# A change to a kernel

A Trainium2 kernel in raw Bass for eight cores. Each change is traced through the code before it is run; then its result is given, and at the end why.

## The inputs

From the reference program:

~~~python
kernel_name = 'mk_early_fusion_d1_tok_img4096_r4_9874d1'
~~~

The reference program's inputs, by name, type and shape, before any split over the cores:

~~~text
x: float32 [16, 128, 64, 2]
txt: float32 [16, 128, 1024]
L0_tok_log_dt: float32 [128]
L0_tok_B: float32 [128, 64, 2]
L0_tok_inv_A_real: float32 [128, 64]
L0_tok_A_imag: float32 [128, 64]
L0_attn_Win: float32 [128, 1024]
L0_attn_bin: float32 [128]
L0_attn_ln1_w: float32 [4, 128]
L0_attn_ln1_b: float32 [4, 128]
L0_attn_phz_re: float32 [4, 128]
L0_attn_phz_im: float32 [4, 128]
L0_attn_lc_re: float32 [4, 128]
L0_attn_lc_im: float32 [4, 128]
L0_attn_sc_lin: float32 [4, 128]
L0_attn_ln2_w: float32 [4, 128]
L0_attn_ln2_b: float32 [4, 128]
L0_attn_W1: float32 [4, 512, 128]
L0_attn_b1: float32 [4, 512]
L0_attn_W2: float32 [4, 128, 512]
L0_attn_b2: float32 [4, 128]
L0_attn_lnl_w: float32 [128]
L0_attn_lnl_b: float32 [128]
L0_attn_Wout: float32 [1024, 128]
L0_attn_bout: float32 [1024]
L0_ffn_gate_w: float32 [8, 1024]
L0_ffn_base_w: float32 [1024, 1024]
L0_ffn_base_b: float32 [1024]
L0_ffn_lora_A: float32 [8, 16, 1024]
L0_ffn_lora_B: float32 [8, 1024, 16]
~~~

## The kernel

This version passes the check below. Parts that the changes do not touch are left out, as marked.

~~~python
from contextlib import ExitStack
import numpy as np
import concourse.bass as bass
from concourse import mybir
F32 = mybir.dt.float32
F32R = mybir.dt.float32r
U32 = mybir.dt.uint32
ALU = mybir.AluOpType
ACT = mybir.ActivationFunctionType
AX = mybir.AxisListType
P = 128
CORES = 8
ALL_BATCH = 16
BATCH = ALL_BATCH // CORES
SEQ = 256
TOK = 128
VOC = 1024
KC = VOC // P
STATES = 64
DIM = 128
DFF = 512
FC = DFF // P
DEPTH = 4
# ... lines 24 to 26 left out
TILES = 2 * BATCH
# ... lines 28 to 30 left out
H_CHUNK = 32
H_BLOCK = 8
# ... lines 33 to 38 left out
CA = BATCH * KC
# ... lines 40 to 52 left out
AG = ER + EXPERTS
HALF = 512
HALVES = VOC // HALF
WF_BASE, WF_AG = 0, KC * VOC
WF_OUT = WF_AG + KC * AG
# ... lines 58 to 64 stand in the diff
assert BATCH == 2
FIRST_ITEMS = [0, BATCH]
LATE_TEXT, LATE_TOKENS = 1, BATCH + 1
def place(hc, i):
    t = TILE_OF[i]
    return hc[:, t // 2, t % 2]
RING = 2
EARLY, EARLY_LAYERS = 8, 1
def double(eng, step, rot, products, layers, m, end):
# ... lines 74 to 93 left out
def made(n, ring=RING):
    return n + (1 + ring)
def half(h):
    return slice(h * HALF, (h + 1) * HALF)
def half_made(n, h, ring=RING):
    return made(HALVES * n + h, HALVES * ring)
def free(n):
    return n + 1
def both_free(n):
    return HALVES * free(n)
def build(nc, log_dt, tok_a, tok_c, txt, win_n, bin_, vecs, b1, w1_t, w2_n, experts, row_bias, out):
    with ExitStack() as whole:
        def sb(ctx, name, shape, dt=F32):
            return ctx.enter_context(nc.sbuf_tensor(name, shape, dt))
        def psum(ctx, name, shape, dt=F32):
            return ctx.enter_context(nc.psum_tensor(name, shape, dt))
        def sem(ctx, name):
            return ctx.enter_context(nc.semaphore(name))
        hc = sb(whole, "hc", [P, BATCH, SEQ // P, DIM])
        row = sb(whole, "row", [P, TILES, VOC])
        ident = sb(whole, "ident", [P, P])
        center = sb(whole, "center", [P, P])
        center_sc = sb(whole, "center_sc", [P, DEPTH, P])
        minus_half = sb(whole, "minus_half", [P, 4])
        vec = sb(whole, "vec", [P, DEPTH, N_VEC])
        b1_sb = sb(whole, "b1_sb", [P, DEPTH, FC])
        w1 = sb(whole, "w1", [P, DEPTH, DFF])
        bin_row = sb(whole, "bin_row", [P, DIM])
        rot = sb(whole, "rot", [P, 2, DEPTH, SEQ])
        rotation_products = sb(whole, "rotation_products", [P, 4, P])
        rate = sb(whole, "rate", [P, DEPTH])
        kT = sb(whole, "kT", [P, CA, TOK])
# ... lines 126 to 141 stand in the diff
        c_in_sb = sb(ctx, "c_in_sb", [P, 2, TOK, BATCH])
        both = sb(ctx, "both", [P, 2, TOK, BATCH])
        pair = sb(ctx, "pair", [P, 2, TOK])
        g1 = sb(ctx, "g1", [P, TOK, BATCH])
        g2 = sb(ctx, "g2", [P, TOK, BATCH])
        small = sb(ctx, "small", [P, 20, TOK])
        half = sb(ctx, "half", [P, DEPTH])
        ph = sb(ctx, "ph", [P, 5, DEPTH])
# ... lines 150 to 161 left out
        n2 = sb(ctx, "n2", [P, H_CHUNK, NB0])
        x = sb(ctx, "xs", [P, RING_BLOCKS, H_BLOCK, BATCH, NA])
        y = sb(ctx, "ys", [P, RING_BLOCKS, 2, H_BLOCK, NB1, NB0])
# ... lines 165 to 171 stand in the diff
        level_ps = psum(ctx, "level_ps", [P, 2 * 512])
        y_ps = psum(ctx, "y1_ps", [P, 512])
        k_bank = [psum(ctx, f"k_ps{k}", [P, 512]) for k in range(2)]
# ... lines 175 to 178 left out
        w_re = level_ps[:, 0:H_CHUNK * (NA + NB1)].rearrange("p (h j) -> p h j", j=NA + NB1)
        x_ps = level_ps[:, H_CHUNK * (NA + NB1):].rearrange("p (h b a) -> p h b a", h=H_BLOCK, b=BATCH)
        first_ps = level_ps[:, 0:512].rearrange("p (k h b) -> p k h b", k=2, b=BATCH)
# ... lines 182 to 259 left out
        def _(pool):
# ... lines 261 to 294 left out
            def tables(q):
                at = slice(q * H_CHUNK, (q + 1) * H_CHUNK)
# ... lines 297 to 305 left out
            def expand_y(n):
                lo = n % PER_CHUNK * H_BLOCK
                hs = slice(lo, lo + H_BLOCK)
# ... lines 309 to 313 left out
            def expand_x(n):
                lo = n % PER_CHUNK * H_BLOCK
                hs, at = slice(lo, lo + H_BLOCK), slice(n * H_BLOCK, (n + 1) * H_BLOCK)
# ... lines 317 to 361 left out
        def _(dve):
# ... lines 363 to 480 left out
            def row_stats(i):
                for k in range(2):
                    if i < BATCH:
                        dve.wait_ge(text_in[i], 16)
                        of = row[:, TILE_OF[i], k * 512:(k + 1) * 512]
                    else:
                        dve.wait_ge(rows_turned, k + 1)
                        of = rows_bank[k].rearrange("p c l -> p (c l)")
                    dve.bn_stats(stats[:, i, k], of).then_inc(stats_made, 1)
                dve.wait_ge(stats_made, 2 * i + 2)
                dve.bn_aggr(mv[:, i], stats[:, i].rearrange("p a b -> p (a b)")).then_inc(mv_made, 1)
# ... lines 492 to 521 left out
        def _(act):
# ... lines 523 to 554 left out
            def move_tokens(g):
                lo, heads = GROUPS[g]
                at = slice(lo, lo + heads)
# ... lines 558 to 609 left out
        def _(pe):
            def expand(n):
# ... lines 612 to 624 left out
                for h in range(0, H_BLOCK, 2):
                    heads = min(4, H_BLOCK - h)
                    to = k_bank[g % 2][:, (first + h) * BATCH * NA:(first + h + heads) * BATCH * NA]
                    for part in range(2):
                        mm = pe.matmul(to, y[:, r, part, h:h + 2].rearrange("p h b c -> p (h b c)"),
                                       x[:, r, h:h + heads].rearrange("p h b a -> p (h b a)"), start=(part == 0), stop=(part == 1))
                mm.then_inc(k_done, 1)
            def project(i):
# ... lines 633 to 638 left out
                for c in range(KC):
                    rows = xT[:, i, c] if i < BATCH else kT[:, (i - BATCH) * KC + c]
                    mm = pe.matmul(proj_bank[i], rows, winc[:, c], start=(c == 0), stop=(c == KC - 1))
                mm.then_inc(proj_done, 1)
            def center_weights():
                pe.wait_ge(center_made, 1)
                pe.wait_ge(win_centered, 1)
                for k, bank in enumerate(winc_bank):
                    for c in range(4):
                        at = slice((4 * k + c) * P, (4 * k + c + 1) * P)
                        mm = pe.matmul(bank[:, c], win[:, at], center[:], start=True, stop=True)
                    mm.then_inc(winc_done, 1)
            def center_bin():
                pe.wait_ge(xT_moved, 2 * BATCH)
                pe.matmul(bin_ps, bin_sb[:].to_broadcast([P, P]), center[:], start=True, stop=True).then_inc(bin_done, 1)
            def turn_text(k):
                b, part = divmod(k, 2)
# ... lines 656 to 658 left out
                for c in range(4):
                    mm = pe.transpose(text_bank[k][:, c], row[:, 2 * b + 1, (4 * part + c) * P:(4 * part + c + 1) * P], ident[:])
                mm.then_inc(text_turned, 1)
# ... lines 662 to 674 left out
            for k in range(2):
                for c in range(4):
                    mm = pe.transpose(rows_bank[k][:, c], kT[:, 4 * k + c], ident[:])
# ... lines 678 to 684 stand in the diff
        CH = SEQ // P
        UNITS = DEPTH * BATCH
        PIECES = LOADS * SPLITS
        GROUP = 4
        assert PIECES == GROUP * (UNITS - 2)
        squares = [buf(f"squares{n}", [P, CH, P]) for n in (1, 2)]
        var = [buf(f"var{n}", [P, CH]) for n in (1, 2)]
        rstd = [buf(f"l_rstd{n}", [P, CH]) for n in (1, 2)]
        xn = [buf(f"xn{n}", [P, CH, P]) for n in (1, 2)]
        w2c = buf("w2c", [P, DEPTH, FC, DIM])
# ... lines 695 to 720 stand in the diff
        top_at = buf("top_at", [P, EXPERTS], U32)
        top_at_f = buf("top_at_f", [P, 2])
        gap = buf("gap", [P, 1])
        ratio = buf("ratio", [P, 1])
        share = buf("share", [P, 2])
        picked = buf("picked", [P, 2, EXPERTS])
        weight = buf("weight", [P, EXPERTS])
        number = buf("number", [P, EXPERTS])
        low = conv_im[:, 0:ER]
        low_hi = buf("low_hi", [P, P], F32R)
        low_lo = buf("low_lo", [P, P], F32R)
        banks = psum(ctx, "banks", [P, 8, 512])
        pair = lambda b: banks[:, b:b + 2].rearrange("p b v -> p (b v)")
# ... lines 734 to 742 stand in the diff
        r_ps = pair(6)
        late_proj_ps = banks[:, 5, 0:P]
        late_rows_ps = [banks[:, b] for b in (6, 7)]
        weights_ps = [banks[:, 6 + k % 2].rearrange("p (c d) -> p c d", d=DIM) for k in range(1 + DEPTH)]
        def t_ps(k, u):
            if u < UNITS - 1:
                return banks[:, 1 if k else 2, 0:SEQ]
            if k:
                return banks[:, 4, SEQ:2 * SEQ] if u == UNITS - 1 else None
            return banks[:, 2, 0:SEQ] if u == UNITS - 1 else banks[:, 0 if u == UNITS else 3, SEQ:2 * SEQ]
# ... lines 753 to 755 left out
        late_aggregated = sem(ctx, "late_aggregated")
# ... lines 757 to 760 left out
        weights_done = sem(ctx, "weights_done")
        weights_made = sem(ctx, "weights_made")
        centered = [sem(ctx, f"centered{n}") for n in (1, 2)]
        var_made = [sem(ctx, f"lvar_made{n}") for n in (1, 2)]
        rstd_made = [sem(ctx, f"lrstd_made{n}") for n in (1, 2)]
        xn_made = [sem(ctx, f"xn_made{n}") for n in (1, 2)]
        turned = [sem(ctx, f"turned{n}") for n in (1, 2)]
        y_made = sem(ctx, "y_made")
# ... lines 769 to 775 stand in the diff
        s_made = sem(ctx, "s_made")
        load_in = [sem(ctx, f"load_in{r}") for r in range(LOAD_RING)]
        rot_steps = sem(ctx, "rot_steps")
# ... lines 779 to 781 left out
        hi_made = sem(ctx, "hi_made")
        lo_made = sem(ctx, "lo_made")
        lo_dve_made = sem(ctx, "lo_dve_made")
        z_made = sem(ctx, "experts_z_made")
        z_hi_made = sem(ctx, "experts_z_hi_made")
        z_lo_made = sem(ctx, "experts_z_lo_made")
        row_b_made = sem(ctx, "experts_row_b_made")
        y_done = sem(ctx, "experts_y_done")
        h2_made = sem(ctx, "experts_h2_made")
        h2_b_made = sem(ctx, "experts_h2_b_made")
        r_counted = sem(ctx, "experts_r_counted")
# ... lines 793 to 799 stand in the diff
        ag_done = sem(ctx, "experts_ag_done")
        ag_base_done = sem(ctx, "experts_ag_base_done")
        weight_made = sem(ctx, "experts_weight_made")
        ag_half_made = sem(ctx, "experts_ag_half_made")
        ag_added = sem(ctx, "experts_ag_added")
        gate_steps = sem(ctx, "experts_gate_steps")
        ratio_made = sem(ctx, "experts_ratio_made")
        low_made = sem(ctx, "experts_low_made")
        low_turned = sem(ctx, "experts_low_turned")
        low_hi_made = sem(ctx, "experts_low_hi_made")
        low_lo_made = sem(ctx, "experts_low_lo_made")
        r_done = sem(ctx, "experts_r_done")
# ... lines 812 to 818 stand in the diff
        def halves(i):
# ... lines 820 to 828 stand in the diff
                slot(t, t % RING, min(2, TILES - 1 - t))
        def carry(eng):
# ... lines 831 to 848 stand in the diff
                    sp.wait_ge(result_made, half_made(t, h))
                    sp.dma_start(out[t // 2, (t % 2) * P:(t % 2 + 1) * P, half(h)], row[:, t, half(h)]).then_inc(stored, 16)
            sp.wait_ge(stored, 16 * TILES * HALVES)
        @block.gpsimd
        def _(pool):
            pool.iota(number[:], pattern=[[1, EXPERTS]], base=0, channel_multiplier=0,
                      allow_small_or_imprecise_dtypes=True).then_inc(x_constants, 1)
            def row_rstd(k, u):
# ... lines 857 to 859 left out
                pool.tensor_tensor(rstd[k][:], var[k][:], minus_half[:, 0:CH], ALU.pow).then_inc(rstd_made[k], 1)
            def split_low(n):
                raw, at = piece(n)
                pool.wait_ge(hi_made, n + 1)
                pool.tensor_tensor(wf[:, 1, at], raw, wf[:, 0, at].bitcast(F32), ALU.subtract).then_inc(lo_made, 1)
            def late_row_rstd():
                pool.wait_ge(late_ve_made, 1)
                pool.tensor_tensor(late_rstd[:], late_ve[:], minus_half[:, 0:1], ALU.pow).then_inc(late_rstd_made, 1)
            def biased_row(t):
# ... lines 869 to 878 stand in the diff
                    row_part(t + 1)
            pool.memset(eps_part[:], (EPS / DIM) ** 0.5).then_inc(eps_made, 1)
            count = [0]
# ... lines 882 to 886 left out
            late = {0: [(slice(EARLY_LAYERS, DEPTH), EARLY, 16), (slice(EARLY_LAYERS, DEPTH), 16, 32)],
                    1: [(slice(EARLY_LAYERS, DEPTH), 32, 64), (slice(1, 2), 64, SEQ)],
# ... lines 889 to 891 left out
            for i in range(UNITS):
                one, two = halves(i)
# ... lines 894 to 897 left out
                if not first_leads(i):
                    row_rstd(0, one)
                for n, (layers, have, want) in enumerate(late.get(i, [])):
                    double(pool, step, rot, rotation_products, layers, have, want)
                    pool.sem_inc(late_rotations, 1)
                    if i == 0 and n == 0:
                        late_row_rstd()
                if i >= 2:
# ... lines 906 to 919 stand in the diff
            slots(pool, slot)
        @block.vector
        def _(dve):
# ... lines 923 to 928 left out
            def normalize(k, u):
                dve.wait_ge(rstd_made[k], u + 1)
                if u > 0:
                    dve.wait_ge(turned[k], u)
                dve.tensor_tensor(xn[k][:], c_ps[u % BATCH], rstd[k][:].unsqueeze(2).to_broadcast([P, CH, P]), ALU.mult).then_inc(xn_made[k], 1)
            def split_low(n):
                raw, at = piece(n)
                dve.wait_ge(hi_made, n + 1)
                dve.tensor_tensor(wf[:, 1, at], raw, wf[:, 0, at].bitcast(F32), ALU.subtract).then_inc(lo_dve_made, 1)
            def copy_first(u):
                dve.wait_ge(var_made[0], u + 1)
                dve.wait_ge(centered[0], u + 1)
                dve.tensor_copy(hc[:, u % BATCH], c_ps[u % BATCH]).then_inc(copied[0], 1)
            def copy_second(u):
                dve.wait_ge(var_made[1], u + 1)
                dve.wait_ge(centered[1], u + 1)
                if u == 0:
                    dve.wait_ge(weights_made, 1)
                dve.tensor_tensor(hc[:, u % BATCH], c_ps[u % BATCH], b2_row[:, u // BATCH].unsqueeze(1).to_broadcast([P, CH, P]),
                                  ALU.add).then_inc(copied[1], 1)
            def late_row_stats():
                for h in range(HALVES):
                    dve.wait_ge(late_rows_turned, h + 1)
# ... lines 952 to 958 stand in the diff
                dve.wait_ge(late_projected, 1)
                dve.wait_ge(late_rstd_made, 1)
                dve.scalar_tensor_tensor(place(hc, LATE_TOKENS), late_proj_ps, late_rstd[:], bin_row[:], ALU.mult, ALU.add
                                         ).then_inc(late_items_made, 1)
            def gate_pick(t):
                g = t * GATE_STEPS
                dve.wait_ge(ag_done, made(t, 1))
                dve.wait_ge(low_made, free(t))
                dve.tensor_copy(ag[:], ag_ps[:, 1]).then_inc(ag_half_made, 1)
                dve.wait_ge(ag_half_made, t + 1)
                dve.tensor_tensor(ag[:], ag_ps[:, 0], ag[:], ALU.add).then_inc(ag_added, 1)
                dve.wait_ge(ag_added, made(t, 1))
# ... lines 971 to 977 stand in the diff
                dve.wait_ge(gate_steps, g + 4)
                for k in range(2):
                    dve.tensor_scalar(picked[:, k], number[:], top_at_f[:, k:k + 1], None, ALU.is_equal).then_inc(gate_steps, 1)
            def gate_weigh(t):
                g = t * GATE_STEPS
                dve.wait_ge(ratio_made, t + 1)
                dve.tensor_scalar(share[:, 0:1], ratio[:], -1.0, 1.0, ALU.mult, ALU.add).then_inc(gate_steps, 1)
                dve.tensor_scalar(share[:, 1:2], ratio[:], 1.0, None, ALU.add).then_inc(gate_steps, 1)
                dve.wait_ge(gate_steps, g + 7)
                dve.tensor_scalar(weight[:], picked[:, 0], share[:, 0:1], None, ALU.mult).then_inc(gate_steps, 1)
            def low_rank(t):
                g = t * GATE_STEPS
                dve.wait_ge(gate_steps, g + 9)
                dve.scalar_tensor_tensor(weight[:], picked[:, 1], share[:, 1:2], weight[:], ALU.mult, ALU.add).then_inc(weight_made, 1)
                dve.wait_ge(weight_made, t + 1)
                dve.wait_ge(low_turned, t + 1)
                dve.tensor_tensor(low.rearrange("p (e r) -> p e r", e=EXPERTS), ag[:, 0:ER].rearrange("p (e r) -> p e r", e=EXPERTS),
                                  weight[:].unsqueeze(2).to_broadcast([P, EXPERTS, RANK]), ALU.mult).then_inc(low_made, 1)
            def finish(t, p):
# ... lines 997 to 1026 stand in the diff
                    dve.tensor_tensor(x_lo[:, p, half(h)], x_ps[:, half(h)], x_hi[:, p, half(h)].bitcast(F32), ALU.subtract
                                      ).then_inc(x_lo_made, 1)
            def low_low(t):
                dve.wait_ge(low_hi_made, t + 1)
                dve.tensor_tensor(low_lo[:], low_ps, low_hi[:].bitcast(F32), ALU.subtract).then_inc(low_lo_made, 1)
            def slot(t, p, after):
                gate_pick(t)
# ... lines 1034 to 1047 stand in the diff
                double_one(dve, step, rot, rotated, l, SEQ // 4, SEQ)
            for i in range(UNITS):
                one, two = halves(i)
                if first_leads(i):
                    if one >= BATCH:
                        copy_first(one)
                    normalize(0, one)
# ... lines 1055 to 1068 left out
                dve.wait_ge(y_made, one + 1)
                if two is not None:
                    dve.wait_ge(y2_made, two + 1)
                dve.tensor_tensor(turned_y, y.unsqueeze(1).to_broadcast([P, 2, SEQ]), rot[:, :, l], ALU.mult).then_inc(turned_y_made, 1)
                if i == 0:
                    late_row_moments()
                for part in range(2):
                    dve.wait_ge(turned_y_made, one + 1)
                    dve.tensor_tensor_scan(gain[:, part], rate[:, l:l + 1].to_broadcast([P, SEQ]), turned_y[:, part],
# ... lines 1078 to 1091 stand in the diff
            dve.sem_inc(result_made, HALVES * RING)
            dve.wait_ge(x_constants, 1)
# ... lines 1094 to 1106 stand in the diff
            def variance(k, u):
                act.wait_ge(centered[k], u + 1)
                if u > 0:
                    act.wait_ge(rstd_made[k], u)
                for c in range(CH):
                    ins = act.activation(squares[k][:, c], c_ps[u % BATCH][:, c], ACT.Square, scale=DIM ** -0.5,
                                         bias=eps_part[:], accum_out=var[k][:, c:c + 1])
                ins.then_inc(var_made[k], 1)
            def split_high(n):
                load, k = divmod(n, SPLITS)
                raw, at = piece(n)
                if k == 0:
                    act.wait_ge(load_in[load % LOAD_RING], 16 * (load // LOAD_RING + 1))
                act.activation(wf[:, 0, at], raw, ACT.Copy).then_inc(hi_made, 1)
            def move_weights(k):
                act.wait_ge(weights_done, k + 1)
                dst = b2_row[:] if k == 0 else w2c[:, k - 1]
                act.activation(dst, weights_ps[k], ACT.Copy).then_inc(weights_made, 1)
            def scaled_second(u):
# ... lines 1126 to 1129 left out
                act.activation(y2[:], t_ps(1, u), ACT.Identity, bias=vec[:, l, LN2_B:LN2_B + 1],
                               scale=vec[:, l, LN2_W:LN2_W + 1]).then_inc(y2_made, 1)
            def hidden_silu(u):
                l = u // BATCH
                for j in range(FC):
                    act.wait_ge(m_done, FC * u + j + 1)
                    if u > 0:
                        act.wait_ge(centered[0], BATCH + u)
                    act.activation(s[:, j], m_ps[j], ACT.Silu, bias=b1_sb[:, l, j:j + 1]).then_inc(s_made, 1)
            def ahead_z(t):
                u = UNITS + t // 2
                act.wait_ge(turned[0], u + 1)
                act.wait_ge(centered[1], UNITS)
                if t >= RING:
                    act.wait_ge(z_lo_made, t - RING + 1)
                act.activation(z[:, t % RING], t_ps(0, u)[:, (t % 2) * P:(t % 2 + 1) * P], ACT.Identity, bias=vec[:, 0, LNL_B:LNL_B + 1],
                               scale=vec[:, 0, LNL_W:LNL_W + 1]).then_inc(z_made, 1)
            def ahead_z_hi(t):
                act.wait_ge(z_made, t + 1)
                if t >= RING:
                    act.wait_ge(y_done, both_free(t - 1))
                act.activation(z_hi[:, t % RING], z[:, t % RING], ACT.Copy).then_inc(z_hi_made, 1)
            def ahead_x(t, p):
                act.wait_ge(ag_base_done, free(t))
# ... lines 1154 to 1159 stand in the diff
                    ahead_z(3)
                    ahead_z_hi(2)
                act.wait_ge(gate_steps, t * GATE_STEPS + 2)
                act.activation(ratio[:], gap[:], ACT.Tanh, scale=0.5).then_inc(ratio_made, 1)
                act.wait_ge(low_turned, made(t, 1))
                act.wait_ge(r_done, both_free(t))
                act.activation(low_hi[:], low_ps, ACT.Copy).then_inc(low_hi_made, 1)
                if t == 0:
# ... lines 1168 to 1173 stand in the diff
                one, two = halves(i)
                if first_leads(i):
                    variance(0, one)
                if two is not None:
                    variance(1, two)
                if not first_leads(i):
                    variance(0, one)
                if i == 0:
                    for h in range(HALVES):
                        act.wait_ge(late_counted, h + 1)
                        act.activation(row[:, TILE_OF[LATE_TOKENS], half(h)], late_rows_ps[h], ACT.Copy).then_inc(late_rows_moved, 1)
                if 1 <= i <= 2:
# ... lines 1186 to 1198 stand in the diff
                    scaled_second(two)
# ... lines 1200 to 1210 stand in the diff
            ahead_z(0)
            ahead_z_hi(0)
            scaled_second(UNITS - 1)
# ... lines 1214 to 1221 stand in the diff
            def keep_clock(n, bank):
                for _ in range(n):
                    pe.matmul(banks[:, bank, SEQ:SEQ + P], ident[:], ident[:], start=True, stop=True)
            def add_state(b, last):
                return pe.matmul(c_ps[b], ident[:], hc[:, b], start=True, stop=last)
            def first_of(u):
                add_state(u, True).then_inc(centered[0], 1)
            def state_before_mix(u):
                pe.wait_ge(xn_made[0], u + 1)
                if u >= BATCH:
# ... lines 1232 to 1240 stand in the diff
                dst = t_ps(k, u)
                for c in range(CH):
                    mm = pe.transpose(dst[:, c * P:(c + 1) * P], xn[k][:, c], ident[:])
                mm.then_inc(turned[k], 1)
            def center_weights(k):
# ... lines 1246 to 1249 left out
                for c in range(FC):
                    w = vec[:, c, B2:B2 + 1].to_broadcast([P, P]) if k == 0 else w2_raw[:, k - 1, c * P:(c + 1) * P]
                    mm = pe.matmul(weights_ps[k][:, c], w, center[:], start=True, stop=True)
                mm.then_inc(weights_done, 1)
            def hidden(u):
# ... lines 1255 to 1258 left out
                for j in range(FC):
                    if j >= 3:
                        pe.wait_ge(s_made, FC * u + j - 2)
                    pe.matmul(m_ps[j], w1[:, l, j * P:(j + 1) * P], y2[:], start=True, stop=True).then_inc(m_done, 1)
# ... lines 1263 to 1266 left out
            def back(u, js=range(FC)):
                l = u // BATCH
                for j in js:
                    pe.wait_ge(s_made, FC * u + j + 1)
                    for c in range(CH):
                        mm = pe.matmul(c_ps[u % BATCH][:, c], s[:, j, c * P:(c + 1) * P], w2c[:, l, j], start=False,
                                       stop=(j == FC - 1 and c == CH - 1))
                if js[-1] == FC - 1:
                    mm.then_inc(centered[0], 1)
            late_kT = kT[:, KC:2 * KC]
            def late_turn():
                per = KC // HALVES
                for h in range(HALVES):
                    for c in range(per):
                        mm = pe.transpose(late_rows_ps[h][:, c * P:(c + 1) * P], late_kT[:, h * per + c], ident[:])
                    mm.then_inc(late_rows_turned, 1)
            def late_project():
                for c in range(KC):
                    mm = pe.matmul(late_proj_ps, late_kT[:, c], winc[:, c], start=(c == 0), stop=(c == KC - 1))
                mm.then_inc(late_projected, 1)
            def wide(dst, x_hi_c, x_lo_c, at, start, stop, hs=range(HALVES), x_lo_at=None):
                for k, (x, lo) in enumerate(((x_hi_c, False), (x_hi_c, True), (x_lo_c, False))):
                    if k == 2 and x_lo_at is not None:
                        pe.wait_ge(x_lo_made, x_lo_at)
                    for h in hs:
                        w = wf[:, int(lo), at + h * HALF:at + (h + 1) * HALF]
                        mm = pe.matmul(dst[:, half(h)], x, w, start=(start and k == 0), stop=(stop and k == 2))
                return mm
            def output(t):
# ... lines 1296 to 1311 stand in the diff
                for c in range(KC):
                    if c % (KC // HALVES) == 0:
                        pe.wait_ge(x_lo_made, half_made(t, c // (KC // HALVES)))
                    cs = slice(c * P, (c + 1) * P)
                    w = wf[:, :, WF_AG + c * AG:WF_AG + (c + 1) * AG]
                    if c == 0:
                        pe.matmul(ag_ps, x_hi[:, p, cs], w, start=True, stop=False)
                    pe.matmul(ag_ps[:, 0], x_lo[:, p, cs], w[:, 0], start=False, stop=False)
                    if c > 0:
                        mm = pe.matmul(ag_ps, x_hi[:, p, cs], w, start=False, stop=c == KC - 1)
                mm.then_inc(ag_done, 1)
            def base(t, p, chunks, hs=range(HALVES)):
                if chunks[0] == 0:
                    pe.wait_ge(result_made, HALVES * (t + RING))
                    pe.wait_ge(x_hi_made, half_made(t, 0))
                for c in chunks:
                    cs = slice(c * P, (c + 1) * P)
                    mm = wide(r_ps, x_hi[:, p, cs], x_lo[:, p, cs], WF_BASE + c * VOC, c == 0, False, hs,
                              half_made(t, 0) if c == 0 else None)
                    if c == KC - 1 and hs[-1] == HALVES - 1:
                        mm.then_inc(ag_base_done, 1)
            def turn_low(t):
                if t == 0:
                    pe.wait_ge(z_made, TILES)
                pe.wait_ge(low_made, made(t, 1))
                pe.wait_ge(low_lo_made, free(t))
                pe.transpose(low_ps, low, ident[:]).then_inc(low_turned, 1)
            def low_output(t, h):
                pe.wait_ge(low_lo_made, made(t, 1))
                wide(r_ps, low_hi[:], low_lo[:], WF_B, False, True, [h]).then_inc(r_done, 1)
# ... lines 1342 to 1359 left out
            for i in range(UNITS):
                one, two = halves(i)
# ... lines 1362 to 1394 left out
            for n in (ag_done, low_turned):
                pe.sem_inc(n, 1)
            for n in (y_done, x_turned, r_done):
                pe.sem_inc(n, HALVES)
            pe.sem_inc(ag_base_done, RING)
            keep_clock(6, 4)
            turn_normal(0, UNITS)
            turn_normal(1, UNITS - 1)
# ... lines 1403 to 1412 stand in the diff
           L0_attn_sc_lin, L0_attn_ln2_w, L0_attn_ln2_b, L0_attn_W1, L0_attn_b1, L0_attn_W2, L0_attn_b2,
           L0_attn_lnl_w, L0_attn_lnl_b, L0_attn_Wout, L0_attn_bout, L0_ffn_gate_w, L0_ffn_base_w,
           L0_ffn_base_b, L0_ffn_lora_A, L0_ffn_lora_B):
# ... lines 1416 to 1420 left out
    once = [np.broadcast_to(arr(v), (DEPTH, DIM)) for v in (L0_attn_lnl_w, L0_attn_lnl_b)]
# ... lines 1422 to 1441 left out
    for core in range(CORES):
# ... lines 1443 to 1453 left out
~~~

## The check

Each version is built for the chip and then run in the instruction-level simulator with its race detector on. The run must end, and the outputs must be finite and agree with the reference within bounds. A version can fail by a data race, a semaphore race, a deadlock, NaN or inf, wrong values, a read of memory that it has not written, or a refusal by the build. The simulator fills memory that was never written with NaN and refuses most reads of bytes that still belong to an earlier tile.

## Change 1, to the kernel above

~~~diff
--- before.py
+++ after.py
@@ -58,7 +58,7 @@
 WF_B = WF_OUT + VOC
 N_WF = WF_B + VOC
 LOADS, SPLITS = DEPTH * BATCH, 3
-LOAD_RING = 3
+LOAD_RING = 4
 WF_PIECE = N_WF // (LOADS * SPLITS)
 assert WF_PIECE * LOADS * SPLITS == N_WF and WF_PIECE % 2 == 0
 TILE_OF = [2 * b + 1 for b in range(BATCH)] + [2 * b for b in range(BATCH)]
@@ -126,16 +126,17 @@
         winc = sb(whole, "winc", [P, KC, DIM])
         state0 = sb(whole, "state0", [P, 2, DEPTH])
         w2_raw = sb(whole, "w2_raw", [P, DEPTH, DFF])
+        mv = sb(whole, "mv", [P, TILES, 2])
         tokens_and_projection(nc, sb, psum, sem, log_dt, tok_a, tok_c, txt, win_n, bin_, vecs, b1, w1_t, w2_n,
                               hc, row, ident, center, center_sc, minus_half, vec, b1_sb, w1, w2_raw, bin_row, rot, rotation_products,
-                              rate, state0, kT, winc)
+                              rate, state0, kT, winc, mv)
         with ExitStack() as late:
             wf = sb(late, "wf", [P, 2, N_WF], F32R)
             layers_and_experts(nc, sb, psum, sem, experts, row_bias, row, hc, ident, center, center_sc, minus_half, vec, b1_sb,
-                               w1, w2_raw, bin_row, rot, rotation_products, rate, state0, kT, winc, wf, out)
+                               w1, w2_raw, bin_row, rot, rotation_products, rate, state0, kT, winc, mv, wf, out)
 def tokens_and_projection(nc, sb, psum, sem, log_dt, tok_a, tok_c, txt, win_n, bin_, vecs, b1, w1_t, w2_n,
                           hc, row, ident, center, center_sc, minus_half, vec, b1_sb, w1, w2_raw, bin_row, rot, rotation_products,
-                          rate, state0, kT, winc):
+                          rate, state0, kT, winc, mv):
     with ExitStack() as ctx:
         ldt = sb(ctx, "ldt", [P, TOK])
         par = sb(ctx, "par", [P, 4, TOK])
@@ -165,7 +166,6 @@
         win = sb(ctx, "win_sb", [P, VOC])
         xT = sb(ctx, "xT", [P, BATCH, KC, P])
         stats = sb(ctx, "stats", [P, TILES, 2, 6])
-        mv = sb(ctx, "mv", [P, TILES, 2])
         var_eps = sb(ctx, "var_eps", [P, TILES])
         rstd = sb(ctx, "rstd", [P, TILES])
         trig_ps = psum(ctx, "trig_ps", [P, 2 * 512])
@@ -678,7 +678,7 @@
                 mm.then_inc(rows_turned, 1)
             project(BATCH)
 def layers_and_experts(nc, sb, psum, sem, experts, row_bias, row, hc, ident, center, center_sc, minus_half, vec, b1_sb,
-                       w1, w2_raw, bin_row, rot, rotation_products, rate, state0, kT, winc, wf, out):
+                       w1, w2_raw, bin_row, rot, rotation_products, rate, state0, kT, winc, mv, wf, out):
     with ExitStack() as ctx:
         def buf(name, shape, dt=F32):
             return sb(ctx, name, shape, dt)
@@ -695,26 +695,28 @@
         b2_row = buf("b2_row", [P, DEPTH, DIM])
         conv_im = buf("conv_im", [P, SEQ])
         rotated = conv_im[:].rearrange("p (k m) -> p k m", k=2)
-        mix = buf("mix", [P, SEQ])
+        conv_re = buf("conv_re", [P, SEQ])
         warm = buf("layers_warm", [P, 1])
         eps_part = buf("eps_part", [P, 1])
         y2 = buf("y2l", [P, SEQ])
         s = buf("s", [P, FC, SEQ])
-        wf_raw = buf("wf_raw", [P, LOAD_RING, SPLITS, WF_PIECE])
+        wf_raw = buf("wf_raw", [P, LOAD_RING - 1, SPLITS, WF_PIECE])
         bias = kT[:].rearrange("p a h -> p (a h)").rearrange("p (k v) -> p k v", k=2)
         late_stats = buf("late_stats", [P, HALVES, 6])
-        late_mv = buf("late_mv", [P, 2])
+        late_mv = mv[:, LATE_TOKENS]
         late_ve = buf("late_ve", [P, 1])
         late_rstd = buf("late_rstd", [P, 1])
-        z = mix[:].rearrange("p (r c) -> p r c", r=RING)
+        z = conv_re[:].rearrange("p (r c) -> p r c", r=RING)
         ag = buf("ag", [P, AG])
         z_hi = buf("z_hi", [P, RING, P], F32R)
         z_lo = buf("z_lo", [P, RING, P], F32R)
         r_stats = buf("r_stats", [P, HALVES, 6])
         r_mv = buf("r_mv", [P, 2])
         r_ve = buf("r_ve", [P, 1])
-        r_rstd = buf("r_rstd", [P, 1])
-        xhat = winc[:].rearrange("p c d -> p (c d)")
+        r_rstd = buf("r_rstd", [P, TILES])
+        sums = buf("sums", [P, 4])
+        bias_mean, wout_mean = sums[:, 0:1], sums[:, 3:4]
+        level = buf("level", [P, TILES])
         x_hi = buf("x_hi", [P, RING, VOC], F32R)
         x_lo = buf("x_lo", [P, RING, VOC], F32R)
         top = buf("top", [P, EXPERTS])
@@ -734,9 +736,10 @@
         c_ps = [banks[:, b, 0:SEQ].rearrange("p (c d) -> p c d", c=CH) for b in (0, 3)]
         turned_y = banks[:, 1].rearrange("p (k l) -> p k l", k=2)
         gain = banks[:, 2].rearrange("p (k l) -> p k l", k=2)
-        y, conv_re = banks[:, 4, 0:SEQ], banks[:, 4, SEQ:2 * SEQ]
+        y = banks[:, 4, 0:SEQ]
         m_ps = [banks[:, 5 + j % 3, 0:SEQ] for j in range(FC)]
         low_ps = banks[:, 3, 0:P]
+        level_ps = banks[:, 2, 0:1]
         ag_ps = banks[:, 0, 0:2 * AG].rearrange("p (k n) -> p k n", k=2)
         y_ps = pair(1)
         x_ps = pair(4)
@@ -769,7 +772,6 @@
         turned_y_made = sem(ctx, "turned_y_made")
         gain_made = sem(ctx, "gain_made")
         conv_made = sem(ctx, "conv_made")
-        mix_made = sem(ctx, "mix_made")
         copied = [sem(ctx, f"copied{n}") for n in (1, 2)]
         y2_made = sem(ctx, "y2l_made")
         m_done = sem(ctx, "m_done")
@@ -793,7 +795,12 @@
         r_aggregated = sem(ctx, "experts_r_aggregated")
         r_ve_made = sem(ctx, "experts_r_ve_made")
         r_rstd_made = sem(ctx, "experts_r_rstd_made")
-        xhat_made = sem(ctx, "experts_xhat_made")
+        bias_counted = sem(ctx, "bias_counted")
+        wout_counted = sem(ctx, "wout_counted")
+        wout_mean_made = sem(ctx, "wout_mean_made")
+        level_done = sem(ctx, "experts_level_done")
+        level_made = sem(ctx, "experts_level_made")
+        row_level_made = sem(ctx, "experts_row_level_made")
         x_turned = sem(ctx, "experts_turned")
         x_hi_made = sem(ctx, "experts_hi_made")
         x_lo_made = sem(ctx, "experts_lo_made")
@@ -812,7 +819,7 @@
         result_made = sem(ctx, "experts_result_made")
         x_constants = sem(ctx, "experts_constants")
         x_waited = sem(ctx, "experts_waited")
-        bias_in = sem(ctx, "experts_bias_in")
+        bias_in = [sem(ctx, f"experts_bias_in{k}") for k in range(2)]
         stored = sem(ctx, "stored")
         block = ctx.enter_context(nc.Block())
         LATE_NEEDED = [0, 4, 6, 7]
@@ -820,9 +827,13 @@
             return (i if i < UNITS else None), (i - 1 if i > 0 else None)
         def first_leads(i):
             return i % 2 == 0
+        shared = w2_raw[:].rearrange("p l f -> p (l f)")[:, 0:SPLITS * WF_PIECE].rearrange("p (k w) -> p k w", k=SPLITS)
+        def place_of(load):
+            r = load % LOAD_RING
+            return wf_raw[:, r] if r < LOAD_RING - 1 else shared
         def piece(n):
             load, k = divmod(n, SPLITS)
-            return wf_raw[:, load % LOAD_RING, k], slice(n * WF_PIECE, (n + 1) * WF_PIECE)
+            return place_of(load)[:, k], slice(n * WF_PIECE, (n + 1) * WF_PIECE)
         GATE_STEPS = 9
         def slots(eng, slot):
             for t in range(TILES):
@@ -831,18 +842,23 @@
             eng.sem_inc(x_waited, 1)
         @block.sync
         def _(sp):
+            def load_bias(k):
+                sp.dma_start(bias[:, k], row_bias[k:k + 1].to_broadcast([P, VOC])).then_inc(bias_in[k], 16)
             for n in range(LOADS):
-                if n == LOAD_RING:
+                if n == 1:
+                    load_bias(0)
+                if n == LOAD_RING - 1:
+                    sp.wait_ge(weights_done, 1 + DEPTH)
+                if n == LOAD_RING + 1:
                     sp.wait_ge(late_projected, 1)
-                    for k in range(2):
-                        sp.dma_start(bias[:, k], row_bias[k:k + 1].to_broadcast([P, VOC])).then_inc(bias_in, 16)
+                    load_bias(1)
                 if n >= LOAD_RING:
                     done = SPLITS * (n - LOAD_RING + 1)
                     sp.wait_ge(lo_made, done - done // GROUP)
                     if done >= GROUP:
                         sp.wait_ge(lo_dve_made, done // GROUP)
                 at = SPLITS * WF_PIECE
-                sp.dma_start(wf_raw[:, n % LOAD_RING], experts[:, n * at:(n + 1) * at].rearrange("p (k w) -> p k w", k=SPLITS)
+                sp.dma_start(place_of(n), experts[:, n * at:(n + 1) * at].rearrange("p (k w) -> p k w", k=SPLITS)
                              ).then_inc(load_in[n % LOAD_RING], 16)
             for t in range(TILES):
                 for h in range(HALVES):
@@ -869,10 +885,10 @@
                 pool.tensor_tensor(row[:, t], row[:, t], bias[:, 0], ALU.add).then_inc(row_b_made, 1)
             def row_part(t):
                 pool.wait_ge(r_ve_made, t + 1)
-                pool.wait_ge(xhat_made, free(t))
-                carry(pool)
-                pool.tensor_tensor(r_rstd[:], r_ve[:], minus_half[:, 0:1], ALU.pow).then_inc(r_rstd_made, 1)
-                pool.wait_ge(xhat_made, made(t, 1))
+                pool.tensor_tensor(r_rstd[:, t:t + 1], r_ve[:], minus_half[:, 0:1], ALU.pow).then_inc(r_rstd_made, 1)
+                if t == 0:
+                    pool.wait_ge(bias_in[1], 16)
+                pool.wait_ge(row_level_made, t + 1)
                 pool.tensor_tensor(row[:, t], row[:, t], bias[:, 1], ALU.add).then_inc(h2_b_made, 1)
             def slot(t, p, after):
                 if after > 0:
@@ -906,14 +922,13 @@
                     for k in range(GROUP - 1):
                         split_low((i - 2) * GROUP + k)
                 if i > UNITS - TILES:
-                    pool.wait_ge(bias_in, 32)
+                    pool.wait_ge(bias_in[0], 16)
                     biased_row(i - (UNITS - TILES) - 1)
             pool.sem_inc(row_b_made, RING)
             pool.sem_inc(h2_b_made, RING)
-            pool.sem_inc(r_rstd_made, 1)
             row_rstd(0, UNITS)
             row_rstd(1, UNITS - 1)
-            pool.wait_ge(z_lo_made, 1)
+            pool.wait_ge(z_lo_made, 2)
             biased_row(TILES - 1)
             row_part(0)
             row_rstd(0, UNITS + 1)
@@ -952,7 +967,7 @@
                     dve.bn_stats(late_stats[:, h], late_rows_ps[h]).then_inc(late_counted, 1)
             def late_row_moments():
                 dve.wait_ge(late_counted, HALVES)
-                dve.bn_aggr(late_mv[:], late_stats[:].rearrange("p a b -> p (a b)")).then_inc(late_aggregated, 1)
+                dve.bn_aggr(late_mv, late_stats[:].rearrange("p a b -> p (a b)")).then_inc(late_aggregated, 1)
                 dve.wait_ge(late_aggregated, 1)
                 dve.tensor_scalar(late_ve[:], late_mv[:, 1:2], EPS, None, ALU.add).then_inc(late_ve_made, 1)
             def late_tokens():
@@ -971,7 +986,8 @@
                 carry(dve)
                 dve.max(top[:], ag[:, ER:AG]).then_inc(gate_steps, 1)
                 dve.wait_ge(gate_steps, g + 1)
-                dve.tensor_tensor(gap[:], top[:, 1:2], top[:, 0:1], ALU.subtract).then_inc(gate_steps, 1)
+                dve.wait_ge(r_rstd_made, t + 1)
+                dve.scalar_tensor_tensor(gap[:], top[:, 1:2], top[:, 0:1], r_rstd[:, t:t + 1], ALU.subtract, ALU.mult).then_inc(gate_steps, 1)
                 dve.max_index(top_at[:], top[:], ag[:, ER:AG]).then_inc(gate_steps, 1)
                 dve.wait_ge(gate_steps, g + 3)
                 dve.tensor_copy(top_at_f[:], top_at[:, 0:2]).then_inc(gate_steps, 1)
@@ -997,30 +1013,40 @@
                 dve.wait_ge(h2_b_made, made(t))
                 for h in range(HALVES):
                     dve.wait_ge(r_done, half_made(t, h, 1))
-                    dve.tensor_tensor(row[:, t, half(h)], r_ps[:, half(h)], row[:, t, half(h)], ALU.add).then_inc(result_made, 1)
+                    dve.scalar_tensor_tensor(row[:, t, half(h)], r_ps[:, half(h)], r_rstd[:, t:t + 1], row[:, t, half(h)],
+                                             ALU.mult, ALU.add).then_inc(result_made, 1)
             def mixed_low(t):
                 p = t % RING
                 dve.wait_ge(z_hi_made, t + 1)
                 if t >= RING:
                     dve.wait_ge(y_done, both_free(t - 1))
                 dve.tensor_tensor(z_lo[:, p], z[:, p], z_hi[:, p].bitcast(F32), ALU.subtract).then_inc(z_lo_made, 1)
+            def wout_level():
+                dve.wait_ge(wout_counted, 2)
+                dve.tensor_tensor(wout_mean, sums[:, 1:2], sums[:, 2:3], ALU.add).then_inc(wout_mean_made, 1)
+            def row_level(t):
+                dve.wait_ge(level_done, t + 1)
+                if t == 0:
+                    dve.wait_ge(bias_counted, 1)
+                at = TILE_OF.index(t)
+                dve.scalar_tensor_tensor(level[:, t:t + 1], level_ps, bias_mean, mv[:, at, 0:1], ALU.add, ALU.add).then_inc(level_made, 1)
             def residual(t):
                 dve.wait_ge(row_b_made, made(t))
+                dve.wait_ge(level_made, t + 1)
                 for h in range(HALVES):
                     dve.wait_ge(y_done, half_made(t, h, 1))
-                    dve.tensor_tensor(row[:, t, half(h)], y_ps[:, half(h)], row[:, t, half(h)], ALU.add).then_inc(h2_made, 1)
+                    dve.scalar_tensor_tensor(row[:, t, half(h)], y_ps[:, half(h)], level[:, t:t + 1], row[:, t, half(h)],
+                                             ALU.subtract, ALU.add).then_inc(h2_made, 1)
+            def row_stats(t):
+                for h in range(HALVES):
                     dve.wait_ge(h2_made, half_made(t, h, 1))
                     dve.bn_stats(r_stats[:, h], row[:, t, half(h)]).then_inc(r_counted, 1)
                 dve.wait_ge(r_counted, HALVES * (t + 1))
-                dve.wait_ge(r_rstd_made, free(t))
-                carry(dve)
                 dve.bn_aggr(r_mv[:], r_stats[:].rearrange("p a b -> p (a b)")).then_inc(r_aggregated, 1)
                 dve.wait_ge(r_aggregated, t + 1)
+                if t > 0:
+                    dve.wait_ge(r_rstd_made, t)
                 dve.tensor_scalar(r_ve[:], r_mv[:, 1:2], EPS, None, ALU.add).then_inc(r_ve_made, 1)
-            def row_normal(t):
-                dve.wait_ge(r_rstd_made, made(t, 1))
-                dve.wait_ge(x_turned, both_free(t))
-                dve.tensor_scalar(xhat[:], row[:, t], r_mv[:, 0:1], r_rstd[:], ALU.subtract, ALU.mult).then_inc(xhat_made, 1)
             def row_low(t, p):
                 for h in range(HALVES):
                     dve.wait_ge(x_hi_made, half_made(t, h))
@@ -1034,14 +1060,15 @@
                 gate_weigh(t)
                 low_rank(t)
                 if t > 0 and after > 0:
+                    row_level(t + 1)
                     residual(t + 1)
+                    row_stats(t + 1)
                 if t == 0:
                     mixed_low(2)
                 low_low(t)
                 if t == 0:
                     mixed_low(3)
                 if after > 0:
-                    row_normal(t + 1)
                     row_low(t + 1, 1 - p)
                 finish(t, p)
             for l in range(EARLY_LAYERS):
@@ -1078,14 +1105,12 @@
                                            state0[:, part, l:l + 1], ALU.mult, ALU.add).then_inc(gain_made, 1)
                 if i == 0:
                     late_tokens()
-                for part, conv in enumerate((conv_re, conv_im[:])):
+                if one > 0:
+                    dve.wait_ge(centered[1], one)
+                for part, conv in enumerate((conv_re[:], conv_im[:])):
                     dve.wait_ge(gain_made, 2 * one + part + 1)
                     dve.tensor_tensor(conv, gain[:, part], rot[:, part, l], ALU.mult).then_inc(conv_made, 1)
-                if one > 0:
-                    dve.wait_ge(centered[1], one)
-                dve.wait_ge(conv_made, 2 * one + 2)
-                dve.tensor_tensor(mix[:], conv_re, conv_im[:], ALU.add).then_inc(mix_made, 1)
-            for n in (xhat_made, ag_added, low_made, low_lo_made):
+            for n in (ag_added, low_made, low_lo_made):
                 dve.sem_inc(n, 1)
             dve.sem_inc(h2_made, HALVES)
             dve.sem_inc(x_lo_made, HALVES * RING)
@@ -1094,13 +1119,17 @@
             normalize(0, UNITS)
             copy_second(UNITS - 1)
             normalize(1, UNITS - 1)
+            wout_level()
             mixed_low(0)
+            row_level(0)
+            residual(0)
             mixed_low(1)
-            residual(0)
-            row_normal(0)
+            row_stats(0)
             row_low(0, 0)
+            normalize(0, UNITS + 1)
+            row_level(1)
             residual(1)
-            normalize(0, UNITS + 1)
+            row_stats(1)
             slots(dve, slot)
         @block.scalar
         def _(act):
@@ -1154,6 +1183,23 @@
                 for h in range(HALVES):
                     act.wait_ge(x_turned, half_made(t, h, 1))
                     act.activation(x_hi[:, p, half(h)], x_ps[:, half(h)], ACT.Copy).then_inc(x_hi_made, 1)
+            def bias_sum():
+                act.wait_ge(bias_in[0], 16)
+                act.activation(x_hi[:, 0], bias[:, 0], ACT.Copy, scale=1.0 / VOC, accum_out=bias_mean).then_inc(bias_counted, 1)
+            def wout_sum(k):
+                if k == 0:
+                    act.wait_ge(bias_counted, 1)
+                    act.wait_ge(hi_made, PIECES)
+                else:
+                    act.wait_ge(wout_counted, 1)
+                    act.wait_ge(lo_made, PIECES - PIECES // GROUP)
+                    act.wait_ge(lo_dve_made, PIECES // GROUP)
+                act.activation(x_hi[:, 0], wf[:, k, WF_OUT:WF_OUT + VOC].bitcast(F32), ACT.Copy, scale=1.0 / VOC,
+                               accum_out=sums[:, 1 + k:2 + k]).then_inc(wout_counted, 1)
+            def level_back(t):
+                act.wait_ge(x_turned, both_free(t + 1))
+                act.wait_ge(r_counted, HALVES * (t + 1))
+                act.activation(row[:, t], row[:, t], ACT.Identity, bias=level[:, t:t + 1]).then_inc(row_level_made, 1)
             def slot(t, p, after):
                 if t == 0:
                     ahead_z(2)
@@ -1168,6 +1214,7 @@
                     ahead_z_hi(3)
                 if after > 0:
                     ahead_x(t + 1, 1 - p)
+                    level_back(t + 1)
             act.activation(warm[:], ident[:, 0:1], ACT.Silu)
             act.wait_ge(eps_made, 1)
             for i in range(UNITS):
@@ -1186,13 +1233,14 @@
                     move_weights(2 + i)
                 if 0 < i < UNITS - 1:
                     split_high((i - 1) * GROUP)
+                if i == UNITS - 1:
+                    wout_sum(0)
                 if two is not None and not first_leads(i):
                     scaled_second(two)
                 l = one // BATCH
                 act.wait_ge(turned[0], one + 1)
                 if one > 0:
                     act.wait_ge(turned_y_made, one)
-                    act.wait_ge(mix_made, one)
                 act.activation(y, t_ps(0, one), ACT.Silu, bias=vec[:, l, LN1_B:LN1_B + 1],
                                scale=vec[:, l, LN1_W:LN1_W + 1]).then_inc(y_made, 1)
                 if two is not None and first_leads(i):
@@ -1200,11 +1248,13 @@
                 if i == 0:
                     for k in range(3):
                         move_weights(k)
+                    bias_sum()
                 if two is not None:
                     hidden_silu(two)
                 if 0 < i < UNITS - 1:
                     for k in range(1, GROUP):
                         split_high((i - 1) * GROUP + k)
+            wout_sum(1)
             act.sem_inc(x_hi_made, HALVES * RING)
             variance(0, UNITS)
             variance(1, UNITS - 1)
@@ -1214,8 +1264,10 @@
             ahead_z(1)
             ahead_z_hi(1)
             hidden_silu(UNITS - 1)
+            act.wait_ge(wout_counted, 2)
             ahead_x(0, 0)
             variance(0, UNITS + 1)
+            level_back(0)
             slots(act, slot)
         @block.tensor
         def _(pe):
@@ -1232,9 +1284,11 @@
                     pe.wait_ge(copied[0], u - BATCH + 1)
                 add_state(u % BATCH, False)
             def center_mix(u):
-                pe.wait_ge(mix_made, u + 1)
-                for c in range(CH):
-                    mm = pe.matmul(c_ps[u % BATCH][:, c], mix[:, c * P:(c + 1) * P], center_sc[:, u // BATCH], start=False, stop=(c == CH - 1))
+                for part, conv in enumerate((conv_re, conv_im)):
+                    pe.wait_ge(conv_made, 2 * u + part + 1)
+                    for c in range(CH):
+                        mm = pe.matmul(c_ps[u % BATCH][:, c], conv[:, c * P:(c + 1) * P], center_sc[:, u // BATCH], start=False,
+                                       stop=(part == 1 and c == CH - 1))
                 mm.then_inc(centered[1], 1)
             def turn_normal(k, u):
                 pe.wait_ge(xn_made[k], u + 1)
@@ -1296,16 +1350,21 @@
                 if t == 0:
                     pe.wait_ge(lo_made, PIECES - PIECES // GROUP)
                     pe.wait_ge(lo_dve_made, PIECES // GROUP)
+                    pe.wait_ge(wout_mean_made, 1)
+                pe.wait_ge(z_made, t + 1)
+                pe.wait_ge(h2_made, both_free(t))
+                pe.matmul(level_ps, z[:, t % RING], wout_mean, start=True, stop=True).then_inc(level_done, 1)
                 pe.wait_ge(z_lo_made, t + 1)
-                pe.wait_ge(h2_made, both_free(t))
                 for h in range(HALVES):
+                    if h == HALVES - 1:
+                        pe.wait_ge(level_made, t + 1)
                     wide(y_ps, z_hi[:, t % RING], z_lo[:, t % RING], WF_OUT, True, True, [h]).then_inc(y_done, 1)
             def turn_rows(t):
-                pe.wait_ge(xhat_made, made(t, 1))
                 pe.wait_ge(x_lo_made, HALVES * (t + RING))
                 for h in range(HALVES):
+                    pe.wait_ge(h2_made, half_made(t, h, 1))
                     for c in range(h * KC // HALVES, (h + 1) * KC // HALVES):
-                        mm = pe.transpose(x_ps[:, c * P:(c + 1) * P], xhat[:, c * P:(c + 1) * P], ident[:])
+                        mm = pe.transpose(x_ps[:, c * P:(c + 1) * P], row[:, t, c * P:(c + 1) * P], ident[:])
                     mm.then_inc(x_turned, 1)
             def low_and_gate(t, p):
                 pe.wait_ge(ag_added, free(t))
@@ -1403,10 +1462,9 @@
             state_before_back(UNITS - 1)
             output(0)
             hidden(UNITS - 1)
+            turn_rows(0)
             back(UNITS - 1)
             output(1)
-            turn_rows(0)
-            keep_clock(2, 6)
             slots(pe, slot)
 def kernel(x, txt, L0_tok_log_dt, L0_tok_B, L0_tok_inv_A_real, L0_tok_A_imag, L0_attn_Win, L0_attn_bin,
            L0_attn_ln1_w, L0_attn_ln1_b, L0_attn_phz_re, L0_attn_phz_im, L0_attn_lc_re, L0_attn_lc_im,
~~~

### Trace

1. Hunks in order.
   - `LOAD_RING` 3→4.
   - `mv` moves from the first stage to `whole` and is passed to both functions.
   - `conv_re` becomes an SBUF buffer in place of `mix`. `wf_raw` keeps 3 places. `late_mv` is `mv[:, 3]`. `r_rstd` is widened to [P,4], `sums` and `level` are new, and `xhat` goes.
   - `level_ps` is bank 2, column 0.
   - `mix_made` and `xhat_made` go. Six semaphores for sums and levels come, and `bias_in` becomes two.
   - The fourth load place is `shared`, in `w2_raw`. SP loads bias 0 at n=1 and bias 1 at n=5.
   - Pool: `row_part` without xhat; `z_lo_made` wait 1→2.
   - DVE: scale by `r_rstd` in gap and finish; `wout_level`, `row_level`, centred `residual`, `row_stats`; mix removed.
   - ACT: `bias_sum`, `wout_sum`, `level_back`.
   - PE: `center_mix` over both conv parts, level matmul in `output`, `turn_rows` from `row`; `turn_rows(0)` moves between `hidden(UNITS - 1)` and `back(UNITS - 1)`, and `keep_clock(2, 6)` goes.

2. Load ring. `PIECES` is GROUP*(UNITS-2)=24 and SPLITS*LOADS=24. `low` is turned into a 128-wide `low_ps`, so ER=128. With 8 experts (the width of `max`), AG=136, N_WF=8192+1088+1024+1024=11328 and WF_PIECE=472. `shared` takes 1416 of the 2048 columns of `w2_raw`. Load 3 waits `weights_done` ≥ 5, so every matmul reading `w2_raw` has ended. ACT moves weights 0–2 at i=0, 3 at i=1 and 4 at i=2; pieces 9–11 are split at i=3, so there is no cycle. Reuse: n=4 waits `lo_made` 3; n=5 has done=6, waits 5 and 1; n=7 has done=12, waits 9 and 3. These are right with DVE taking every fourth piece. `load_in[load % 4]` at 16*(load//4+1) matches.

3. Bias. `bias[:, 0]` is kT columns 0–7 and `late_kT` is 8–15. Loading bias 0 at n=1 leaves `late_kT` alone, and bias 1 waits `late_projected`. Pool and ACT wait on the proper one of the two semaphores. This closes.

4. `conv_re` in SBUF. Can DVE overwrite it while PE reads? `dve.wait_ge(centered[1], one)` now precedes both writes. PE waits `conv_made` 2u+1, then 2u+2; for u=3 that is 7 and 8. Two accumulating products replace the sum. ACT no longer waits `mix_made`, but bank 4 then holds only `y` during the loop, guarded by `turned_y_made`. `z` is written after `centered[1]` = UNITS, and `low` after DVE's own wait of the same value in `copy_second(7)`. Closed.

5. `mv` contents. `row_stats(i)` in the first stage covers items 0–2, since item 2 waits `stats_made` 6; item 3 is written by the late `bn_aggr`. TILE_OF=[1,3,0,2], so `row_level` for t=0..3 reads items 2,0,3,1. Item 3 is needed at t=2, long after `late_aggregated` on the same DVE. Closed.

6. Algebra. `level` is mean(row)+mean(bias 0)+z·mean(Wout). `residual` subtracts it, so the row is centred. The gate, base and low-rank products are linear in the unscaled row, `gap` and `finish` multiply by `r_rstd`, and a positive scale keeps the top two. `level_back` restores the level before bias 1. The sums dump into `x_hi[:, 0]`, chained by `bias_counted` and `wout_counted`, and `ahead_x(0, 0)` waits `wout_counted` 2. Consistent.

7. `level_ps` in bank 2 shares the upper half of `y_ps`. PE waits `h2_made` both_free(t): 2 at t=0 (seeded), 4 at t=1, 8 at t=3, so the previous y is read out. The h=1 product waits `level_made` t+1, so DVE has read the column before PE returns to bank 2. h=0 goes to bank 1. Closed.

8. Could `bn_aggr` overwrite `r_mv` before `r_ve` is read? For t=1, DVE runs `normalize(0, UNITS + 1)` first; its `rstd_made` comes from Pool after `row_part(0)`, which waits `r_ve_made` 1. For t=2 and 3 `gate_pick` waits `r_rstd_made` t. Closed. Nothing here rests on `carry`.

9. `level_back(t)` waits `x_turned` both_free(t+1), that is 2(t+2) with a seed of 2, and `r_counted` 2(t+1). For t=0 these are 4 and 2: both transposed halves and both statistics are done before the row changes. Pool's bias add waits `row_level_made`. Closed.

10. The moved `turn_rows(0)`. Which banks? `x_ps = pair(4)` is banks 4 and 5; h=0 fills bank 4 and h=1 fills all of bank 5. `m_ps = [banks[:, 5 + j % 3, 0:SEQ] ...]` puts j=0 and j=3 both in bank 5. ACT reads them in `hidden_silu(7)`: `act.activation(s[:, j], m_ps[j], ACT.Silu, ...)`.
   Bank 4 first: `t_ps(1, 7)` is there, read by `scaled_second(7)`. That precedes `hidden_silu(7)` on ACT, and PE passes `hidden(7)` j=3 only at `s_made` 29, an increment of the j=0 silu, so the bank 4 read is past.

11. Now bank 5. In `hidden(7)` PE waits at j=3 for `s_made` 4*7+3-2=29, which covers only the read of j=0. It then writes `m_ps[3]` in bank 5 and increments `m_done`. ACT still has to read j=1, 2 and 3; the last read is signalled by `s_made` 32. Before the change, `back(7)` stood between: its `pe.wait_ge(s_made, FC * u + j + 1)` reaches 32 before `turn_rows(0)`. Now `back` comes after.
   The waits in `turn_rows(0)` are `x_lo_made` ≥ 4, met by DVE's seed of HALVES*RING=4, and `h2_made` 3 and 4, from `residual(0)`.

12. Does `h2_made` 4 imply `s_made` 32 by another road? `residual(0)` waits `row_b_made` (Pool, i=5), `level_made` 1 and `y_done`, all fed by `output(0)`, which precedes `hidden(7)`. DVE before it needs `wout_counted` 2, `z_hi_made` 1 and `bias_counted`, all ACT work earlier than `hidden_silu(7)`. Nothing waits on the j=3 silu. PE program order binds only PE's own writes.
   So the h=1 transposes write columns 0–511 of bank 5 while ACT may be reading columns 0–255 of it. The Trainium skill's PSUM page states that two engines on one bank and quadrant at once collide, and that the hardware does not arbitrate.
   In time it is also likely: after `s_made` 29 ACT has three activations left, while `residual(0)` could start before `hidden(7)` and may be finished.

13. Remaining places. Cycle check for the new order: `turn_rows(0)` needs only `residual(0)`, which needs only `output(0)`, so PE goes on to `back(7)`. ACT reaches `ahead_x(0, 0)` after its silu. Pool waits `z_lo_made` 2, which DVE gives after `residual(0)` without Pool's later work. No deadlock is seen. The new operands are legal: one PSUM tensor input per DVE instruction, and Pool touches SBUF only.

14. Weighing. The arithmetic, ring and level counts hold. The one fault is the missing order between ACT's read of `m_ps[3]` and PE's write of the upper half of `x_ps` in bank 5. It is absent from the dependence graph on every schedule, so a race detector should report it before wrong values matter. The forecast is a data race in PSUM bank 5.

Verdict before the run: it fails with a data race (chance of passing: 6 in 100).

### Result

The version failed with a data race.

~~~text
PsumBankConflict: PSUM bank conflict (core 0): Activation READ(banks) and the earlier PE WRITE(banks) both use PSUM bank 5, partitions 0-31, and nothing orders them: the earlier instruction is PE instruction #458 and engine Activation is only synchronized with PE instructions through #450.
Prior Instruction I-2399 :  PE Matmult out=[dt.float32@banks_set+2944:[[4096, 128], [1, 128]]] in=[dt.float32@ident_set:[[128, 128], [1, 128]], dt.float32@row_set+896:[[4096, 128], [1, 128]]] start_tensor_calc=True stop_tensor_calc=True is_transpose=True tile_size=(128, 128) tile_position=(0, 0)  update:S[experts_turned]++1
Current Instruction I-1915 : ACT Activation wait:S[centered1]>=9 out=[dt.float32@s_set+768:[[1024, 128], [1, 256]]] in=[dt.float32@banks_set+2560:[[4096, 128], [1, 256]], dt.float32@b1_sb_set+15:[[16, 128], [1, 1]], 1, 0] func=ActivationFunctionType.Silu  update:S[s_made]++1
~~~

## Trying a fix

Steps 11 and 12 found this. The message's `banks_set+2560` read into `s_set+768` is the j=3 silu of `hidden_silu(7)`; `banks_set+2944`, PE #458, is the last transpose of `turn_rows(0)`, in bank 5. The h=1 transposes need `s_made` at 32, while h=0 may stay early.

~~~diff
--- before.py
+++ after.py
@@ -1364,4 +1364,6 @@
                 for h in range(HALVES):
                     pe.wait_ge(h2_made, half_made(t, h, 1))
+                    if t == 0 and h == HALVES - 1:
+                        pe.wait_ge(s_made, FC * UNITS)
                     for c in range(h * KC // HALVES, (h + 1) * KC // HALVES):
                         mm = pe.transpose(x_ps[:, c * P:(c + 1) * P], row[:, t, c * P:(c + 1) * P], ident[:])
~~~

`FC * UNITS` is 32, the full count of `s_made`, so all silus have read banks 5 to 7 before bank 5 is rewritten. ACT reaches that count from `m_done` 32, already issued by `hidden(7)`, so no cycle arises. Bank 4 is covered by `s_made` 29. The remaining risk is a fault hidden by this one, chiefly the rewrite of `z` in `ahead_z(3)` against the level matmul of `output(1)`, whose order likely rests on left-out lines. Chance of passing: 86 in 100.

The patched version passed the check.

The pass confirms that waiting for `s_made` 32 before the h=1 transposes removes the race, with h=0 still early; the patched version was not run on a chip. It is a cure. It gives up an overlap: `back(7)` follows the wait, so its products for j=0 to 2 now wait for all four silus. The forecast's doubt about `ahead_z(3)` was a guess at left-out lines; the simulator reported nothing there.

## Why change 1 failed

The deciding rule is on the Trainium skill's PSUM page: two engines must be kept apart by bank and quadrant, even at disjoint columns like the named pair's. In the earlier kernel `back(7)` stood before `turn_rows(0)`, and its `pe.wait_ge(s_made, FC * u + j + 1)` reached 32. A chip would be harmed where the accesses overlap, with `PSUM_COLLISION` and wrong reads; c=4 and c=5 also overwrite the columns being read.

The trace in hindsight. The forecast was right, by the right cause. Steps 10 to 12 decided it: bank 5 shared, `s_made` 29 against 32, and no other path to the last silu.

Step 12 is false in "all fed by `output(0)`": `row_b_made` 3 comes from Pool, whose loop runs `biased_row(0)` to `biased_row(2)` at i=5 to 7, three increments, before its seed of RING=2; only `level_made` and `y_done` follow from `output(0)`. The step's "Pool, i=5" is therefore early as well: that increment is only the first in program order. The conclusion stands, since Pool's part does not wait on the j=3 silu either. Step 13 repeats the slip in "which needs only `output(0)`": `residual(0)` also needs Pool's `row_b_made` and ACT's sums. In the printed lines neither waits on `turn_rows(0)` or on anything PE issues after it, so its finding of no deadlock stands.

Step 2's 472-column piece rested on EXPERTS=8 and ER=128, whose definitions are left out. The patched version keeps the load ring, the levels and the rest of the change and passes, which supports them in the simulator only; no hunk was tested alone.

To carry over. When a PSUM access is moved ahead of a block, list the waits inside that block and check whether one of them alone ordered it after another engine's access to the same bank and quadrant, which may go under another view's name.
